# A change to a kernel

A Trainium2 kernel in raw Bass. Each change is traced through the code before it is run; then its result is given, and at the end why.

## The inputs

The reference program's inputs, by name, type and shape:

~~~text
x: float32 [16, 256, 512]
ctx_2048: float32 [16, 256, 512]
L0_attn_W_Q: float32 [16, 512, 128]
L0_attn_W_K: float32 [16, 512, 128]
L0_attn_W_V: float32 [16, 512, 128]
L0_attn_W_O: float32 [16, 128, 512]
L0_attn_b_Q: float32 [16, 128]
L0_attn_b_K: float32 [16, 128]
L0_attn_b_V: float32 [16, 128]
L0_attn_b_O: float32 [512]
L0_xattn_Wh: float32 [4, 128, 128]
L0_xattn_wg_w: float32 [512, 512]
L0_xattn_wo_w: float32 [512, 512]
L0_xattn_gn_gamma: float32 [512]
L0_xattn_gn_beta: float32 [512]
L0_ffn_w1: float32 [1408, 512]
L0_ffn_w2: float32 [1408, 512]
L0_ffn_w3: float32 [512, 1408]
~~~

## The kernel

This version passes the check below. Parts that the changes do not touch are left out, as marked.

~~~python
from contextlib import ExitStack
import concourse.bass as bass
from concourse import mybir
F32 = mybir.dt.float32
F32R = mybir.dt.float32r
ACT = mybir.ActivationFunctionType
ALU = mybir.AluOpType
AX_X = mybir.AxisListType.X
P = 128
BATCH, SEQ, DIM = 16, 256, 512
HEADS, DH = 16, 128
CH = DIM // P
TPB = SEQ // P
# ... lines 14 to 18 left out
KEYS = P + SEQ
# ... lines 20 to 22 left out
XH = DIM // DH
# ... lines 24 to 26 left out
ABS_COLS = DIM * FF // P // (GROUPS * BATCH)
# ... lines 28 to 31 left out
def after(events):
    return events + 1
class Batch:
    def __init__(self, c, it=0, hg=0):
# ... lines 36 to 38 left out
        self.index = 2 * it + c
        at = c if isinstance(it, int) else None
        self.first, self.second, self.last = (at == 0), (at == 1), (at == BATCH - 1)
        self.all = BATCH * hg + self.index
        self.start = isinstance(self.all, int) and self.all < 2
        self.end = self.last and isinstance(hg, int) and hg == GROUPS - 1
    def next(self):
        return Batch(0, 0, self.hg + 1) if self.last else Batch(self.c + 1, self.it, self.hg)
    def prev(self):
        return Batch(BATCH - 1, 0, self.hg - 1) if self.first else Batch(self.c - 1, self.it, self.hg)
def over_batches(eng, body):
    body(Batch(0))
    with eng.Fori(0, (BATCH - 2) // 2) as it:
        body(Batch(1, it))
        body(Batch(2, it))
    body(Batch(BATCH - 1))
# ... lines 55 to 77 left out
def decoder_kernel(nc, t, out):
    with ExitStack() as ctx:
        def sb(name, shape, dt=F32, scope=ctx):
            return scope.enter_context(nc.sbuf_tensor(name, shape, dt))
        def sem(name):
            return ctx.enter_context(nc.semaphore(name))
# ... lines 84 to 86 left out
        acc = sb("acc", [P, TILES, DIM])
        ident = sb("ident", [P, P])
        mask = sb("mask", [P, SEQ])
        bias_all = sb("bias_all", [P, GROUPS * 3 * GH])
        bo_rows = sb("bo_rows", [P, DIM])
# ... lines 92 to 99 left out
        phase_a = ExitStack()
# ... lines 101 to 103 left out
        x_raw = sb("x_raw", [P, 2, CH * SEQ], F32, phase_a)
        x_hi = sb("x_hi", [P, 2, CH, SEQ], F32R, phase_a)
        x_lo = sb("x_lo", [P, 2, CH, SEQ], F32R, phase_a)
        q_hi = sb("q_hi", [P, SEQ], F32R, phase_a)
        q_lo = sb("q_lo", [P, SEQ], F32R, phase_a)
        k_hi = sb("k_hi", [P, SEQ], F32R, phase_a)
        k_lo = sb("k_lo", [P, SEQ], F32R, phase_a)
        v_hi = sb("v_hi", [P, 2, TPB, GH * DH], F32R, phase_a)
        v_lo = sb("v_lo", [P, 2, TPB, GH * DH], F32R, phase_a)
        z_hi = sb("z_hi", [P, 2, GH, SEQ], F32R, phase_a)
        z_lo = sb("z_lo", [P, 2, GH, SEQ], F32R, phase_a)
        probs = sb("probs", [P, KEYS], F32, phase_a)
        pt_hi = sb("pt_hi", [P, KEYS], F32R, phase_a)
        pt_lo = sb("pt_lo", [P, KEYS], F32R, phase_a)
        negmax = sb("negmax", [P, TPB], F32, phase_a)
        rowsum = sb("rowsum", [P, TPB], F32, phase_a)
        inv = sb("inv", [P, TPB], F32, phase_a)
        w_abs = sb("w_abs", [P, 2, 3 * ABS_COLS], F32, phase_a)
        phase_a.close()
        cross = ExitStack()
        ctx_raw = sb("ctx_raw", [P, 2, CH * SEQ], F32, cross)
        ctx_hi = sb("ctx_hi", [P, 2, CH, SEQ], F32R, cross)
        ctx_lo = sb("ctx_lo", [P, 2, CH, SEQ], F32R, cross)
        xn = sb("xn", [P, 2, TPB, DIM], F32, cross)
        xt_hi = sb("xt_hi", [P, 2, CH, SEQ], F32R, cross)
        xt_lo = sb("xt_lo", [P, 2, CH, SEQ], F32R, cross)
        a_hi = sb("a_hi", [P, XH, KEYS], F32R, cross)
        a_lo = sb("a_lo", [P, XH, KEYS], F32R, cross)
        ones_r = sb("ones_r", [P, P], F32R, cross)
        wh_hi = sb("wh_hi", [P, XH, DH], F32R, cross)
        wh_lo = sb("wh_lo", [P, XH, DH], F32R, cross)
        cross_1 = ExitStack()
# ... lines 136 to 161 stand in the diff
        f_raw = sb("f_raw", [P, RING, 512], F32, ffn)
        f_neg = sb("f_neg", [P, 2, 512], F32, ffn)
        f_w = sb("f_w", [P, 3 * FC, 512], F32R, ffn)
        xn2 = sb("xn2", [P, 2, TPB, DIM], F32, ffn)
        xt2_hi = sb("xt2_hi", [P, 2, CH, SEQ], F32R, ffn)
        xt2_lo = sb("xt2_lo", [P, 2, CH, SEQ], F32R, ffn)
        sig = sb("sig", [P, 2, 512], F32, ffn)
        hid = sb("hid", [P, 2, 512], F32, ffn)
        hid_hi = sb("hid_hi", [P, 2, 512], F32R, ffn)
        hid_lo = sb("hid_lo", [P, 2, 512], F32R, ffn)
        y3 = sb("y3", [P, 4, DIM], F32, ffn)
        ffn.close()
        def bias_of(b, kind, h):
            column = (b.hg * 3 + kind) * GH + h
            return bias_all[:, column:column + 1] if isinstance(column, int) else bias_all[:, bass.ds(column, 1)]
        UNIT_V, UNIT_QK, UNIT_O = 0, 4, 12
        def unit_qk(kind, h):
            return UNIT_QK + 2 * h + kind
        s_const = sem("s_const")
        s_primed = sem("s_primed")
        s_wdma = [sem(f"s_wdma{i}") for i in range(RING)]
        s_xdma = [sem(f"s_xdma{i}") for i in range(2)]
        s_accin = [sem(f"s_accin{i}") for i in range(2)]
        progress = (s_bias, s_whi, s_wlo, s_x, s_q, s_k, s_v, s_o, s_scores, s_pt, s_z,
         s_qhi, s_khi, s_vhi, s_exp, s_pthi, s_zhi,
         s_max, s_qlo, s_klo, s_vlo, s_inv, s_norm, s_ptlo, s_zlo, s_acc, s_xhi) = tuple(
            sem(n) for n in
            "s_bias s_whi s_wlo s_x s_q s_k s_v s_o s_scores s_pt s_z "
            "s_qhi s_khi s_vhi s_exp s_pthi s_zhi "
# ... lines 191 to 197 stand in the diff
                 "s_g s_ghi s_glo s_whsplit s_wh s_araw s_ahi s_alo s_back s_xv s_xvhi s_xvlo s_xo s_gate s_relu "
                 "s_yc s_ys s_wy s_wyt s_wythi s_wytlo s_xout s_res s_gohi s_golo s_abs s_ones "
                 "s_tot s_totps s_thr s_neg s_fw s_up s_sig s_hid s_hhi s_hlo s_down s_y3 s_y3n s_yout").split()
        (s_bo, s_bn, s_aggr, s_var, s_rdev, s_mean, s_xn, s_xt, s_xthi, s_xtlo, s_ctxhi, s_ctxlo, s_xq, s_xqhi, s_xqlo, s_xs,
         s_g, s_ghi, s_glo, s_whsplit, s_wh, s_araw, s_ahi, s_alo, s_back, s_xv, s_xvhi, s_xvlo, s_xo, s_gate,
         s_relu, s_yc, s_ys, s_wy, s_wyt, s_wythi, s_wytlo, s_xout, s_res, s_gohi, s_golo, s_abs, s_ones,
         s_tot, s_totps, s_thr, s_neg, s_fw, s_up, s_sig, s_hid, s_hhi, s_hlo, s_down, s_y3, s_y3n,
         s_yout) = later = tuple(sem(n) for n in names)
        block = ctx.enter_context(nc.Block())
        @block.sync
        def _(sp):
            def load_w(hg, u):
                if not (isinstance(hg, int) and hg * UNITS + u < RING):
                    sp.wait_ge(s_wlo, after(hg * UNITS + u - RING + 1))
                sp.dma_start(w_raw[:, u % RING, :], pick(t["w_attn"].rearrange("u p n -> p u n"), hg * UNITS + u)
                             ).then_inc(s_wdma[u % RING], 16)
            def load_abs(b):
                if not b.start:
                    sp.wait_ge(s_abs, after(b.all - 1))
                sp.dma_start(w_abs[:, b.slot, :], pick(t["w_abs"].rearrange("b p n -> p b n"), b.all)
                             ).then_inc(s_absdma[b.slot], 16)
            def load_residual(b):
                if not b.start:
                    sp.wait_ge(s_accin[b.slot], 16 * b.half)
                sp.dma_start(pick(acc, TPB * b.index, TPB), pick(t["x"], TPB * b.index, TPB)
                             ).then_inc(s_accin[b.slot], 16)
            def load_x(b, residual):
                if not b.start:
                    sp.wait_ge(s_x, after(b.all - 1))
                sp.dma_start(x_raw[:, b.slot, :], pick(t["xT"].rearrange("b p n -> p b n"), b.index)
# ... lines 228 to 230 left out
            def inner_x(hg, residual):
                with sp.Fori(0, (BATCH - 2) // 2) as it:
# ... lines 233 to 240 left out
                load_x(Batch(1, 0, hg + 1), False)
                for u in range(RING, UNITS):
                    load_w(hg + 1, u)
                load_abs(Batch(1, 0, hg + 1))
            load_x(Batch(0), False)
            for u in range(2):
                load_w(0, u)
            for dst, src in ((bias_all, "biases"), (ident, "identity"), (mask, "causal"), (bo_rows, "b_o")):
                sp.dma_start(dst[:, :], t[src]).then_inc(s_const, 16)
                if src == "biases":
                    load_w(0, 2)
                    load_w(0, 3)
            load_residual(Batch(0))
            sp.wait_ge(s_primed, 2)
            for u in range(RING, UNITS):
                load_w(0, u)
                if u == 9:
                    load_x(Batch(1), True)
            load_abs(Batch(0))
            load_abs(Batch(1))
            inner_x(0, True)
            ahead(0)
            with sp.Fori(1, GROUPS - 1) as hg:
                inner_x(hg, False)
                ahead(hg)
            inner_x(GROUPS - 1, False)
            sp.wait_ge(s_acc, after(GROUPS * TILES))
            for dst, src in ((wx_raw, "w_head"), (decay, "decay")):
                sp.dma_start(dst[:, :, :], t[src]).then_inc(s_const2, 16)
            def load_ctx(n, b):
                if not isinstance(n, int) or n >= 2:
# ... lines 272 to 287 stand in the diff
            sp.wait_ge(s_res, after(TILES))
            for u in range(3 * FC):
                if u >= RING:
                    sp.wait_ge(s_fw, after(u - RING + 1))
                sp.dma_start(f_raw[:, u % RING, :], t["w_ffn"][u, :, :]).then_inc(s_fdma[u % RING], 16)
            def store(p):
                for k in range(4):
                    sp.wait_ge(s_y3n, after(4 * p + k + 1))
                    sp.dma_start(pick(out, 4 * p + k), y3[:, k, :]).then_inc(s_yout, 16)
            with sp.Fori(0, PAIRS) as p:
                store(p)
            sp.wait_ge(s_yout, after(16 * TILES))
        @block.gpsimd
        def _(pool):
            for group in progress, later:
                for s in group:
                    pool.sem_inc(s, 1)
                pool.sem_inc(s_primed, 1)
            def split_x(b):
                pool.wait_ge(s_xdma[b.slot], (PAIRS * b.hg + b.half + 1) * 16)
                if not b.start:
                    pool.wait_ge(s_k, after(GH * (b.all - 1)))
                hi = x_hi[:, b.slot, :, :].rearrange("p c n -> p (c n)")
                pool.nop(nofuse=True)
                nc.gpsimd.tensor_copy(hi, x_raw[:, b.slot, :]).then_inc(s_xhi, 1)
                pool.wait_ge(s_xhi, after(b.all + 1))
                nc.gpsimd.tensor_tensor(out=x_lo[:, b.slot, :, :].rearrange("p c n -> p (c n)"),
                                        in0=x_raw[:, b.slot, :], in1=hi.bitcast(F32),
                                        op=ALU.subtract).then_inc(s_x, 1)
            def add_bo(b):
                pool.wait_ge(s_accin[b.slot], 16 * (b.half + 1))
                for tt in range(TPB):
                    a = pick(acc, TPB * b.index + tt)
                    nc.gpsimd.tensor_tensor(out=a, in0=a, in1=bo_rows[:, :], op=ALU.add).then_inc(s_bo, 1)
            def group_0(b):
                if b.first:
                    pool.wait_ge(s_const, 64)
                    pool.wait_ge(s_x, after(1))
                add_bo(b)
                if not b.last:
                    split_x(b.next())
            over_batches(pool, group_0)
            with pool.Fori(1, GROUPS) as hg:
                split_x(Batch(0, 0, hg))
                with pool.Fori(0, (BATCH - 2) // 2) as it:
                    split_x(Batch(1, it, hg))
                    split_x(Batch(2, it, hg))
                split_x(Batch(BATCH - 1, 0, hg))
            pool.wait_ge(s_acc, after(GROUPS * TILES))
            for constant, value in ((power_all[:, :, :], -0.5), (power[:, :, :], -0.5),
                                    (ones_r[:, :].bitcast(F32), 1.0), (zeros[:, :], 0.0)):
                nc.gpsimd.memset(constant, value).then_inc(s_ones, 1)
            def inverse_root(n, k, count, out_ap):
                pool.wait_ge(s_var, after(n + 1))
                nc.gpsimd.tensor_tensor(out=out_ap, in0=variance[:, k:k + count, :], in1=power[:, 0:count, :],
                                        op=ALU.pow).then_inc(s_rdev, 1)
            def stat_column(which, tile, count, column):
                st = stats[which][:, tile:tile + count, :] if isinstance(tile, int) else \
                    stats[which][:, bass.ds(tile, count), :]
                return st[:, :, column:column + 1]
            def ctx_split(n, b):
                pool.wait_ge(s_ctxhi, after(n + 1))
                nc.gpsimd.tensor_tensor(out=ctx_lo[:, b.slot, :, :].rearrange("p c n -> p (c n)"),
# ... lines 351 to 363 stand in the diff
                    inverse_root(n + k, 2 + k % 2, 1, rdev[:, k % 2:k % 2 + 1, :])
                    if more and k < 2:
                        ctx_split(2 * p + BATCH + 2 + k, Batch(2 + k, p))
                for k in range(4):
                    inverse_root(n + 4 + k, k % 2, 1, stat_column(1, 4 * p + k, 1, 1))
            with pool.Fori(0, PAIRS - 1) as p:
                pass_2(p, True)
            pass_2(PAIRS - 1, False)
            with pool.Fori(0, PAIRS) as p:
                for k in range(0, 4, 2):
                    inverse_root(1 + 2 * TILES + 2 * p + k // 2, k, 2, rdev[:, k:k + 2, :])
        @block.tensor
        def _(pe):
            def mm3(out_ap, left, right, first, last):
                (lh, ll), (rh, rl) = left, right
                pe.matmul(out_ap, lh, rh, start=first, stop=False, skip_group_check=True)
                pe.matmul(out_ap, lh, rl, start=False, stop=False, skip_group_check=True)
                return pe.matmul(out_ap, ll, rh, start=False, stop=last, skip_group_check=True)
            def project(ps, kind, h, b, done):
                u = unit_qk(kind, h)
                for c in range(CH):
                    w = [x[:, u, c * DH:(c + 1) * DH] for x in (w_hi, w_lo)]
                    x = [x[:, b.slot, c, :] for x in (x_hi, x_lo)]
                    mm = mm3(ps[:, 0:SEQ], w, x, c == 0, c == CH - 1)
                mm.then_inc(done, 1)
            def queries_keys(b, h, part):
                if b.first:
                    pe.wait_ge(s_wlo, after(b.hg * UNITS + unit_qk(part, h) + 1))
                if h == 0 and part == 0:
                    pe.wait_ge(s_x, after(b.all + 1))
                project(ps_k if part else ps_q, part, h, b, s_k if part else s_q)
            def values(b, tt, part):
# ... lines 396 to 399 left out
                for c in HALVES[part]:
                    if b.first:
# ... lines 402 to 404 left out
                    mm = mm3(ps_v[:, :], x, w, c == 0, c == CH - 1)
# ... lines 406 to 421 left out
            def mix(b, h):
# ... lines 423 to 427 left out
                for kt in range(TPB):
                    v = [x[:, b.slot, kt, h * DH:(h + 1) * DH] for x in (v_hi, v_lo)]
                    p = [x[:, 0:SEQ] if kt == 0 else x[:, SEQ:KEYS] for x in (pt_hi, pt_lo)]
                    mm = mm3(ps_z[:, kt * P:SEQ], v, p, kt == 0, kt == TPB - 1)
                mm.then_inc(s_z, 1)
            def outputs(b, tt, part):
# ... lines 434 to 437 left out
                for h in HALVES[part]:
                    if b.first:
# ... lines 440 to 451 left out
            def attend(b):
                for h in range(GH):
# ... lines 454 to 458 left out
                    for part in range(2):
                        if h < TPB and not (b.start and b.first):
# ... lines 461 to 470 left out
            def transpose_rows(rows, slot, base):
                for c in range(CH):
                    for tt in range(TPB):
                        mm = pe.transpose(bank[base + c // 2][:, c % 2 * SEQ + tt * P:c % 2 * SEQ + (tt + 1) * P],
# ... lines 475 to 477 left out
            pe.wait_ge(s_const2, 32)
            for h in range(XH):
# ... lines 480 to 486 left out
            def cross_rows(b):
                pe.wait_ge(s_xn, after(b.index + 1))
                pe.wait_ge(s_xtlo, after(b.index))
                transpose_rows(xn, b.slot, 0)
            def cross_queries(b):
                pe.wait_ge(s_xtlo, after(b.index + 1))
                pe.wait_ge(s_xqlo, after(b.index))
                for h in range(XH):
                    g = [x[:, h, :] for x in (g_hi, g_lo)]
                    x = [x[:, b.slot, h, :] for x in (xt_hi, xt_lo)]
                    mm = mm3(bank[2 + h // 2][:, h % 2 * SEQ:(h % 2 + 1) * SEQ], g, x, True, True)
                mm.then_inc(s_xq, 1)
            def cross_scores(b):
                pe.wait_ge(s_xqlo, after(b.index + 1))
                pe.wait_ge(s_ctxlo, after(b.index + 1))
                for h in range(XH):
                    for kt in range(TPB):
                        c = [x[:, b.slot, h, kt * P:(kt + 1) * P] for x in (ctx_hi, ctx_lo)]
                        q = [x[:, b.slot, h, kt * P:SEQ] for x in (xq_hi, xq_lo)]
                        mm = mm3(bank[4 + h][:, kt * SEQ:kt * SEQ + SEQ - kt * P], c, q, False, b.last)
                mm.then_inc(s_xs, 1)
            cross_rows(Batch(0))
            for h in range(XH):
# ... lines 510 to 512 left out
            def pass_1(b):
                if not b.last:
                    cross_rows(b.next())
                cross_queries(b)
                if not b.first:
                    cross_scores(b.prev())
            over_batches_1(pe, pass_1)
            def cross_values(p, j, tt):
                pe.wait_ge(s_ctxlo, after(2 * p + BATCH + j + 1))
                for h in range(XH):
# ... lines 523 to 529 left out
            def cross_mix(p, st):
                for h in range(XH):
# ... lines 532 to 535 left out
                    if st == 1:
                        a = [x[:, h, SEQ:KEYS] for x in (a_hi, a_lo)]
# ... lines 538 to 543 left out
            def gate_rows(p, k, parts=range(2)):
# ... lines 545 to 549 left out
                for c in [c for part in parts for c in HALVES[part]]:
                    x = [x[:, k // 2, c, k % 2 * P:(k % 2 + 1) * P] for x in (xt_hi, xt_lo)]
                    mm = mm3(bank[0], x, [x[:, 0, c, :] for x in (wgo_hi, wgo_lo)], c == 0, c == CH - 1)
                if parts[-1] == 1:
                    mm.then_inc(s_gate, 1)
            def turn_wy(p, k):
                pe.wait_ge(s_wy, after(4 * p + k + 1))
                for c in range(CH):
                    mm = pe.transpose(bank[2 + k % 2][:, c * P:(c + 1) * P], gate[:, k, c * P:(c + 1) * P],
                                      ident[:, :])
                mm.then_inc(s_wyt, 1)
            def cross_output(p, k):
# ... lines 562 to 564 left out
                elif k:
                    pe.wait_ge(s_res, after(4 * p + k - 1))
                for c in range(CH):
                    mm = mm3(bank[1 - k % 2], [x[:, k % 2, c, :] for x in (wyt_hi, wyt_lo)],
                             [x[:, 1, c, :] for x in (wgo_hi, wgo_lo)], c == 0, c == CH - 1)
# ... lines 570 to 584 left out
            pe.wait_ge(s_golo, after(1))
            def pass_2(p, more):
# ... lines 587 to 610 left out
                pe.wait_ge(s_golo, after(2))
# ... lines 612 to 627 left out
            def up(p, f, first):
                if first:
# ... lines 630 to 634 left out
                for m in range(2):
                    for c in range(CH):
                        w = f_w[:, 3 * f + m, c * P:(c + 1) * P]
                        for i, x in enumerate((xt2_hi, xt2_lo)):
                            mm = pe.matmul(bank[f % 2 * 2 + m].rearrange("p (j n) -> p j n", j=2), w, x[:, :, c, :],
                                           start=(c == 0 and i == 0), stop=(c == CH - 1 and i == 1),
                                           skip_group_check=True)
                mm.then_inc(s_up, 1)
            def down(p, f, first):
                if first:
# ... lines 645 to 657 left out
            def pass_3(p, first, more):
                for f in range(FC):
                    up(p, f, first)
# ... lines 661 to 663 left out
                    if f >= 1:
                        down(p, f - 1, first)
# ... lines 666 to 668 left out
                down(p, FC - 1, first)
# ... lines 670 to 675 left out
        def _(act):
            def split_w(hg, u):
                act.wait_ge(s_wdma[u % RING], (hg * (UNITS // RING) + u // RING + 1) * 16)
                if not isinstance(hg, int) or hg:
                    if u >= UNIT_O:
                        act.wait_ge(s_o, after(hg * TILES))
                    elif UNIT_V <= u < UNIT_V + CH:
# ... lines 683 to 685 left out
                nc.scalar.copy(w_hi[:, u, :], w_raw[:, u % RING, :]).then_inc(s_whi, 1)
            def qk_hi(b, h, part):
# ... lines 688 to 690 left out
                nc.scalar.activation((k_hi if part else q_hi)[:, :], (ps_k if part else ps_q)[:, 0:SEQ],
                                     ACT.Identity, bias=bias_of(b, part, h)
                                     ).then_inc(s_khi if part else s_qhi, 1)
            def v_split(b, tt):
                act.wait_ge(s_v, after(TPB * b.all + tt + 1))
                nc.scalar.copy(v_hi[:, b.slot, tt, :], ps_v[:, :]).then_inc(s_vhi, 1)
# ... lines 697 to 703 left out
            def pt_split(b, h):
                n = GH * b.all + h
                act.wait_ge(s_pt, after(n + 1))
                nc.scalar.copy(pt_hi[:, :], ps_pt[:, 0:KEYS]).then_inc(s_pthi, 1)
            def z_split(b, h):
# ... lines 709 to 711 left out
                nc.scalar.activation(z_hi[:, b.slot, h, :], ps_z[:, 0:SEQ], ACT.Identity,
# ... lines 713 to 721 left out
            nc.scalar.copy(x_hi[:, 0, :, :].rearrange("p c n -> p (c n)"), x_raw[:, 0, :]).then_inc(s_xhi, 1)
# ... lines 723 to 732 left out
            def attend(b):
                for h in range(GH):
# ... lines 735 to 740 left out
                    for u in SPLIT_FIRST[h] if b.first else ():
                        split_w(b.hg, u)
                    for u in SPLIT_LAST[h] if b.last and not b.end else ():
# ... lines 744 to 746 left out
                    z_split(b, h)
                    if h == 1:
                        sum_abs(b)
            over_groups(act, attend)
            act.wait_ge(s_acc, after(GROUPS * TILES))
            act.wait_ge(s_const2, 32)
            def ctx_split(n, b):
                act.wait_ge(s_ctxdma[b.slot], (n // 2 + 1) * 16 if isinstance(n, int) else
                            (b.half + 1) * 16 if n is b.index else (b.half + 1 + PAIRS) * 16)
                nc.scalar.copy(ctx_hi[:, b.slot, :, :].rearrange("p c n -> p (c n)"), ctx_raw[:, b.slot, :]
                               ).then_inc(s_ctxhi, 1)
            def split_banks(hi, base, done):
                nc.scalar.copy(hi, psum[:, base:base + 2, :]).then_inc(done, 1)
            def xt_split(n, slot, base):
                act.wait_ge(s_xt, after(n + 1))
                split_banks(xt_hi[:, slot, :, :].rearrange("p (a c) n -> p a (c n)", a=2), base, s_xthi)
            def xq_split(b):
                act.wait_ge(s_xq, after(b.index + 1))
                if not b.start:
                    act.wait_ge(s_xs, after(b.index - 1))
                split_banks(xq_hi[:, b.slot, :, :].rearrange("p (a h) n -> p a (h n)", a=2), 2, s_xqhi)
            act.wait_ge(s_g, after(1))
            nc.scalar.copy(g_hi[:, :, :].rearrange("p h e -> p (h e)"), bank[2]).then_inc(s_ghi, 1)
            nc.scalar.copy(wh_hi[:, :, :].rearrange("p h e -> p (h e)"), wx_raw[:, 0, :]).then_inc(s_whsplit, 1)
            xt_split(0, 0, 0)
            def pass_1(b):
                if not b.start:
                    act.wait_ge(s_xs, after(b.index - 1))
                ctx_split(b.index, b)
                if not b.last:
                    if not b.first:
# ... lines 778 to 783 stand in the diff
            act.wait_ge(s_xq, after(BATCH - 1))
            xt_split(BATCH, 0, 0)
            act.wait_ge(s_xs, after(BATCH))
            ctx_split(BATCH + 1, Batch(1))
            act.wait_ge(s_araw, after(3))
            nc.scalar.copy(a_hi[:, :, :], a_raw[:, :, :]).then_inc(s_ahi, 1)
            def xv_split(p, j, tt):
                act.wait_ge(s_xv, after(4 * p + 2 * j + tt + 1))
                act.wait_ge(s_xo, after(2 * p))
                nc.scalar.copy(xv_hi[:, tt, :, j, :], bank[2 + tt].rearrange("p (h e) -> p h e", h=XH)
                               ).then_inc(s_xvhi, 1)
            def keep_rows(n, rows, j, p):
                act.wait_ge(s_xn, after(n + 1))
                nc.scalar.copy(pick(acc, 4 * p + 2 * j, TPB), rows[:, j, :, :]).then_inc(s_back, 1)
# ... lines 798 to 804 stand in the diff
                act.wait_ge(s_xout, after(4 * p + k - 1) if k else after(4 * p))
                nc.scalar.copy(wyt_hi[:, k % 2, :, :].rearrange("p c n -> p (c n)"), bank[2 + k % 2]
                               ).then_inc(s_wythi, 1)
            for tt in range(TPB):
                xv_split(0, 0, tt)
# ... lines 810 to 821 stand in the diff
                        act.wait_ge(s_xv, after(4 * p + 2 * j + 2))
                        ctx_split(2 * p + BATCH + 2 + j, Batch(2 + j, p))
                relu(p, 0)
                if more:
                    xv_split(p + 1, 0, 0)
                    xv_split(p + 1, 0, 1)
                relu(p, 1)
                if more:
                    xt_split(2 * p + BATCH + 2, 0, 2)
                    keep_rows(2 * p + BATCH + 2, xn, 0, p + 1)
                relu(p, 2)
                if more:
                    xv_split(p + 1, 1, 0)
                    xv_split(p + 1, 1, 1)
                wyt_split(p, 0)
                relu(p, 3)
                for k in range(1, 4):
                    wyt_split(p, k)
                if more:
                    xt_split(2 * p + BATCH + 3, 1, 2)
                    keep_rows(2 * p + BATCH + 3, xn, 1, p + 1)
            with act.Fori(0, PAIRS - 1) as p:
                pass_2(p, True)
            pass_2(PAIRS - 1, False)
            def xt2_split(p, j):
                act.wait_ge(s_xt, after(2 * p + 2 * BATCH + j + 1))
                split_banks(xt2_hi[:, j, :, :].rearrange("p (a c) n -> p a (c n)", a=2), 2 - 2 * j, s_xthi)
            def hidden(p, f):
                n = FC * p + f
                act.wait_ge(s_up, after(n + 1))
                act.wait_ge(s_hid, after(n - min(f, 1)))
# ... lines 853 to 855 left out
                nc.scalar.copy(hid_hi[:, f % 2, :], hid[:, f % 2, :]).then_inc(s_hhi, 1)
# ... lines 857 to 871 left out
        def _(dve):
            def split_w(hg, u):
                dve.wait_ge(s_whi, after(hg * UNITS + u + 1))
                nc.vector.tensor_tensor(out=w_lo[:, u, :], in0=w_raw[:, u % RING, :],
                                        in1=w_hi[:, u, :].bitcast(F32), op=ALU.subtract).then_inc(s_wlo, 1)
            def low(out_ap, ps, bias_ap, hi_ap, done):
                nc.vector.scalar_tensor_tensor(out=out_ap, in0=ps, scalar=bias_ap, in1=hi_ap.bitcast(F32),
                                               op0=ALU.add, op1=ALU.subtract).then_inc(done, 1)
            def qk_lo(b, h, part):
                n = GH * b.all + h
                dve.wait_ge(s_khi if part else s_qhi, after(n + 1))
                low((k_lo if part else q_lo)[:, :], (ps_k if part else ps_q)[:, 0:SEQ], bias_of(b, part, h),
                    (k_hi if part else q_hi)[:, :], s_klo if part else s_qlo)
            def v_split(b, tt):
                dve.wait_ge(s_vhi, after(TPB * b.all + tt + 1))
                nc.vector.tensor_tensor(out=v_lo[:, b.slot, tt, :], in0=ps_v[:, :],
                                        in1=v_hi[:, b.slot, tt, :].bitcast(F32),
                                        op=ALU.subtract).then_inc(s_vlo, 1)
            def row_max(b, h):
# ... lines 891 to 893 left out
                for qt in range(TPB):
                    s = ps_s[:, qt * P:qt * P + (qt + 1) * P]
                    nc.vector.tensor_tensor_reduce(s, s, mask[:, SEQ - (qt + 1) * P:SEQ], -SCALE, 3e38,
# ... lines 897 to 905 left out
            def pt_split(b, h):
                n = GH * b.all + h
                dve.wait_ge(s_pthi, after(n + 1))
                nc.vector.tensor_tensor(out=pt_lo[:, :], in0=ps_pt[:, 0:KEYS], in1=pt_hi[:, :].bitcast(F32),
                                        op=ALU.subtract).then_inc(s_ptlo, 1)
            def z_split(b, h):
                n = GH * b.all + h
                dve.wait_ge(s_zhi, after(n + 1))
                low(z_lo[:, b.slot, h, :], ps_z[:, 0:SEQ], bias_of(b, 2, h), z_hi[:, b.slot, h, :], s_zlo)
            def add_output(b, tt):
                n = TPB * b.index + tt
# ... lines 917 to 929 left out
            def row_stats_1(b, tt):
                dve.wait_ge(s_acc, after(TPB * b.all + tt + 1))
                dve.nop(nofuse=True)
                nc.vector.bn_stats(bn_raw[:, tt, :], pick(acc, TPB * b.index + tt)).then_inc(s_bn, 1)
            def keep_stats_1(b):
                n = TPB * b.index
# ... lines 936 to 944 left out
            nc.vector.tensor_tensor(out=x_lo[:, 0, :, :].rearrange("p c n -> p (c n)"), in0=x_raw[:, 0, :],
                                    in1=x_hi[:, 0, :, :].rearrange("p c n -> p (c n)").bitcast(F32),
                                    op=ALU.subtract).then_inc(s_x, 1)
# ... lines 948 to 957 left out
            def attend(b):
                for h in range(GH):
                    row_max(b, h)
                    if isinstance(b.hg, int) and b.hg == GROUPS - 1 and not b.first:
                        if 1 <= h <= TPB:
                            row_stats_1(b.prev(), h - 1)
                        elif h == GH - 1:
                            keep_stats_1(b.prev())
                    if b.first and not (h == 0 and b.start):
                        for u in SPLIT_FIRST[h - 1] if h else SPLIT_LAST[GH - 1]:
                            split_w(b.hg, u)
                    if b.last and h and not b.end:
# ... lines 970 to 979 left out
                    if h < TPB:
                        if not (b.start and b.first):
                            add_output(b.prev(), h)
                    elif not b.end:
# ... lines 984 to 994 left out
            def minus(out_ap, a, hi, done):
                nc.vector.tensor_tensor(out=out_ap, in0=a, in1=hi.bitcast(F32), op=ALU.subtract).then_inc(done, 1)
# ... lines 997 to 1006 left out
            def normal_rows(which, tile, rows, slot):
                for tt in range(TPB):
                    st = pick(stats[which], tile + tt)
                    last = nc.vector.tensor_scalar(rows[:, slot, tt, :], pick(acc, tile + tt), st[:, 0:1], st[:, 1:2],
                                                   ALU.subtract, ALU.mult)
                last.then_inc(s_xn, 1)
            def norm_1(b):
                if not b.start:
                    dve.wait_ge(s_xt, after(b.index - 1))
                normal_rows(0, TPB * b.index, xn, b.slot)
            def xt_low(n, slot, base, hi, lo):
                dve.wait_ge(s_xthi, after(n + 1))
                minus(lo[:, slot, :, :].rearrange("p (a c) n -> p a (c n)", a=2), psum[:, base:base + 2, :],
                      hi[:, slot, :, :].rearrange("p (a c) n -> p a (c n)", a=2), s_xtlo)
            def xq_low(b):
                dve.wait_ge(s_xqhi, after(b.index + 1))
                minus(xq_lo[:, b.slot, :, :].rearrange("p (a h) n -> p a (h n)", a=2), psum[:, 2:4, :],
                      xq_hi[:, b.slot, :, :].rearrange("p (a h) n -> p a (h n)", a=2), s_xqlo)
# ... lines 1025 to 1030 left out
            for i, sign in enumerate((0.5, -0.5)):
                nc.vector.tensor_scalar(thr[:, i, :], bank[3][:, 0:3], 1.0 / (DIM * FF), 1e-8, ALU.mult, ALU.add
# ... lines 1033 to 1038 left out
            minus(g_lo[:, :, :].rearrange("p h e -> p (h e)"), bank[2],
# ... lines 1040 to 1042 left out
            minus(wh_lo[:, :, :].rearrange("p h e -> p (h e)"), wx_raw[:, 0, :],
                  wh_hi[:, :, :].rearrange("p h e -> p (h e)"), s_wh)
            def pass_1(b):
                if not b.last:
                    xt_low(b.next().index, b.next().slot, 0, xt_hi, xt_lo)
                xq_low(b)
                if isinstance(b.index, int) and b.index >= BATCH - 2:
                    dve.wait_ge(s_xt, after(b.index + 1))
                    normal_rows(0, TPB * b.slot, xn, b.slot)
                else:
                    norm_1(b.next().next())
            over_batches_1(dve, pass_1)
            dve.wait_ge(s_xs, after(BATCH))
            nc.vector.tensor_tensor(out=a_raw[:, :, :], in0=psum[:, 4:8, 0:KEYS], in1=decay[:, :, :],
                                    op=ALU.mult).then_inc(s_araw, 1)
            dve.wait_ge(s_araw, after(1))
            flat = a_raw[:, :, :].rearrange("p h n -> p (h n)")
            nc.vector.scalar_tensor_tensor(out=flat, in0=flat, scalar=-1.0, in1=flat, op0=ALU.mult, op1=ALU.max
                                           ).then_inc(s_araw, 1)
            dve.wait_ge(s_araw, after(2))
            nc.vector.tensor_scalar(flat, flat, 1.0, None, ALU.max).then_inc(s_araw, 1)
            def norm_2(p, j):
                n = 2 * p + j
                dve.wait_ge(s_xt, after(n + BATCH - 1))
                dve.wait_ge(s_back, after(n - 1))
                normal_rows(0, TPB * n, xn, j)
            def xv_low(p, j, tt):
                dve.wait_ge(s_xvhi, after(4 * p + 2 * j + tt + 1))
                minus(xv_lo[:, tt, :, j, :], bank[2 + tt].rearrange("p (h e) -> p h e", h=XH),
                      xv_hi[:, tt, :, j, :], s_xvlo)
            xt_low(BATCH, 0, 0, xt_hi, xt_lo)
            for tt in range(TPB):
                xv_low(0, 0, tt)
            for tt in range(TPB):
# ... lines 1077 to 1087 stand in the diff
                return psum[:, 4 + 2 * (k % 2):6 + 2 * (k % 2), :].rearrange(
                    "p a (h j e) -> p (a h) j e", h=2, j=2)[:, :, k // 2, :]
            def group_stats(p, k):
                dve.wait_ge(s_xo, after(2 * p + k % 2 + 1))
                row_variance(8 * p + N1 + k, 8 * p + S1 + k, 2, 2 + k % 2, [group(p, k)], GN_EPS)
            def group_norm(p, k):
                y = y_raw[:, k % 2, :]
                nc.vector.scalar_tensor_tensor(out=y.rearrange("p (h e) -> p h e", h=XH), in0=group(p, k),
                                               scalar=bn[:, 2 + k % 2, 0:1],
                                               in1=gamma[:, :].rearrange("p (h e) -> p h e", h=XH),
                                               op0=ALU.subtract, op1=ALU.mult).then_inc(s_yc, 1)
                dve.wait_ge(s_yc, after(4 * p + k + 1))
                dve.wait_ge(s_rdev, after(8 * p + S1 + k + 1))
                nc.vector.scalar_tensor_tensor(out=y, in0=y, scalar=rdev[:, k % 2, 0:1], in1=beta[:, :],
                                               op0=ALU.mult, op1=ALU.add).then_inc(s_ys, 1)
            def gated(p, k):
                dve.wait_ge(s_relu, after(4 * p + k + 1))
                dve.wait_ge(s_ys, after(4 * p + k + 1))
                nc.vector.tensor_tensor(out=gate[:, k, :], in0=gate[:, k, :], in1=y_raw[:, k % 2, :],
                                        op=ALU.mult).then_inc(s_wy, 1)
            def wyt_low(p, k):
                dve.wait_ge(s_wythi, after(4 * p + k + 1))
                minus(wyt_lo[:, k % 2, :, :].rearrange("p c n -> p (c n)"), bank[2 + k % 2],
                      wyt_hi[:, k % 2, :, :].rearrange("p c n -> p (c n)"), s_wytlo)
            def residual(p, k):
                tile = 4 * p + k
                dve.wait_ge(s_back, after(2 * p + k // 2 + 1))
                dve.wait_ge(s_xout, after(tile + 1))
                a = pick(acc, tile)
                nc.vector.tensor_tensor(out=a, in0=bank[1 - k % 2], in1=a, op=ALU.add).then_inc(s_res, 1)
# ... lines 1118 to 1168 left out
            def ternary(u):
# ... lines 1170 to 1174 left out
                nc.vector.scalar_tensor_tensor(out=f_w[:, u, :], in0=f_raw[:, u % RING, :],
                                               scalar=thr[:, 0, m:m + 1], in1=f_neg[:, u % 2, :],
                                               op0=ALU.is_gt, op1=ALU.subtract).then_inc(s_fw, 1)
# ... lines 1178 to 1183 left out
            def hidden_low(p, f):
                dve.wait_ge(s_hhi, after(FC * p + f + 1))
                minus(hid_lo[:, f % 2, :], hid[:, f % 2, :], hid_hi[:, f % 2, :], s_hlo)
# ... lines 1187 to 1196 left out
            def last_rows(p, k):
                dve.wait_ge(s_rdev, after(2 * p + S2 + k // 2 + 1))
                for i in range(k, k + 2):
                    nc.vector.tensor_scalar(y3[:, i, :], y3[:, i, :], bn[:, i, 0:1], rdev[:, i, 0:1],
                                            ALU.subtract, ALU.mult).then_inc(s_y3n, 1)
            xt_low(2 * BATCH, 0, 2, xt2_hi, xt2_lo)
            xt_low(2 * BATCH + 1, 1, 0, xt2_hi, xt2_lo)
            def pass_3(p, first, more):
                if first:
                    for u in range(3):
                        ternary(u)
                for f in range(FC):
                    if first and f + 1 < FC:
# ... lines 1210 to 1213 left out
                    if not first and f < 4:
# ... lines 1215 to 1228 left out
def kernel(**inputs):
# ... lines 1230 to 1235 left out
    for g in range(GROUPS):
        hs = range(g * GH, (g + 1) * GH)
        q = [i["L0_attn_W_Q"][h].reshape(CH, P, DH).transpose(1, 0, 2).reshape(P, 512) for h in hs]
        k = [i["L0_attn_W_K"][h].reshape(CH, P, DH).transpose(1, 0, 2).reshape(P, 512) for h in hs]
        v = _np.concatenate([i["L0_attn_W_V"][h].reshape(CH, P, 1, DH) for h in hs], axis=2).reshape(CH, P, GH * DH)
# ... lines 1241 to 1243 left out
    gam = 1.0 - 2.0 ** (-5.0 - _np.arange(XH))
    expo = _np.arange(SEQ)[None, :] - _np.arange(SEQ)[:, None]
    full = _np.where(expo <= 0, gam[:, None, None] ** _np.minimum(expo, 0), 0.0)
    full = (full / _np.sqrt(full.sum(-1))[:, None, :] / _np.sqrt(float(DH))).transpose(2, 0, 1)
    by_chunks = lambda w: w.reshape(CH, P, -1).transpose(1, 0, 2)
    w1, w2, w3 = (i[f"L0_ffn_w{n}"] for n in (1, 2, 3))
    w_ffn = _np.stack([w1.reshape(FC, P, CH, P).transpose(0, 3, 2, 1).reshape(FC, P, 512),
                       w2.reshape(FC, P, CH, P).transpose(0, 3, 2, 1).reshape(FC, P, 512),
                       w3.T.reshape(FC, P, DIM)], axis=1)
    wh = i["L0_xattn_Wh"]
    in_rows = lambda v: _np.broadcast_to(v, (P, DIM))
    arrays = {
        "xT": i["x"].reshape(BATCH, SEQ, CH, P).transpose(0, 3, 2, 1).reshape(BATCH, P, CH * SEQ),
        "x": i["x"].reshape(TILES, P, DIM).transpose(1, 0, 2),
# ... lines 1258 to 1260 left out
        "ctxT": i["ctx_2048"].reshape(BATCH, SEQ, CH, P).transpose(0, 3, 2, 1).reshape(BATCH, P, CH * SEQ),
# ... lines 1262 to 1264 left out
        "gamma": in_rows(i["L0_xattn_gn_gamma"]),
        "beta": in_rows(i["L0_xattn_gn_beta"]),
        "w_gate": by_chunks(i["L0_xattn_wg_w"]),
        "w_out": by_chunks(i["L0_xattn_wo_w"]),
# ... lines 1269 to 1281 left out
    out = nc.dram_tensor("out_0", (BATCH, SEQ, DIM), F32, kind="ExternalOutput").ap()
# ... lines 1283 to 1285 left out
~~~

## The check

Each version is built for the chip and then run in the instruction-level simulator with its race detector on. The run must end, and the outputs must be finite and agree with the reference within bounds. A version can fail by a data race, a semaphore race, a deadlock, NaN or inf, wrong values, a read of memory that it has not written, or a refusal by the build. The simulator fills memory that was never written with NaN and refuses most reads of bytes that still belong to an earlier tile.

## Change 1, to the kernel above

~~~diff
--- before.py
+++ after.py
@@ -136,26 +136,28 @@
         wtot = sb("wtot", [P, 3], F32, cross_1)
         zeros = sb("zeros", [P, P], F32, cross_1)
         power_all = sb("power_all", [P, TILES, 1], F32, cross_1)
+        xq_hi = sb("xq_hi", [P, 2, XH, SEQ], F32R, cross_1)
+        xq_lo = sb("xq_lo", [P, 2, XH, SEQ], F32R, cross_1)
         wx_raw = sb("wx_raw", [P, 2, XH * DH], F32, cross_1)
         decay = sb("decay", [P, XH, KEYS], F32, cross_1)
         a_raw = sb("a_raw", [P, XH, KEYS], F32, cross_1)
         g_hi = sb("g_hi", [P, XH, DH], F32R, cross_1)
         g_lo = sb("g_lo", [P, XH, DH], F32R, cross_1)
-        xq_hi = sb("xq_hi", [P, 2, XH, SEQ], F32R, cross_1)
-        xq_lo = sb("xq_lo", [P, 2, XH, SEQ], F32R, cross_1)
         cross_1.close()
         cross_2 = ExitStack()
-        wgo_hi = sb("wgo_hi", [P, 2, CH, DIM], F32R, cross_2)
-        wgo_lo = sb("wgo_lo", [P, 2, CH, DIM], F32R, cross_2)
-        gamma = sb("gamma", [P, DIM], F32, cross_2)
-        beta = sb("beta", [P, DIM], F32, cross_2)
         xv_hi = sb("xv_hi", [P, TPB, XH, 2, DH], F32R, cross_2)
         xv_lo = sb("xv_lo", [P, TPB, XH, 2, DH], F32R, cross_2)
         gate = sb("gate", [P, 4, DIM], F32, cross_2)
-        wgo_raw = gate
         y_raw = sb("y_raw", [P, 2, DIM], F32, cross_2)
         wyt_hi = sb("wyt_hi", [P, 2, CH, P], F32R, cross_2)
         wyt_lo = sb("wyt_lo", [P, 2, CH, P], F32R, cross_2)
+        gamma = sb("gamma", [P, DIM], F32, cross_2)
+        beta = sb("beta", [P, DIM], F32, cross_2)
+        wgo_hi = sb("wgo_hi", [P, 2, CH, DIM], F32R, cross_2)
+        unsplit = ExitStack()
+        wgo_raw = sb("wgo_raw", [P, 2, CH, DIM], F32, unsplit)
+        unsplit.close()
+        wgo_lo = sb("wgo_lo", [P, 2, CH, DIM], F32R, cross_2)
         cross_2.close()
         cross.close()
         ffn = ExitStack()
@@ -191,7 +193,8 @@
             "s_max s_qlo s_klo s_vlo s_inv s_norm s_ptlo s_zlo s_acc s_xhi".split())
         s_out = sem("s_out")
         s_ctxdma = [sem(f"s_ctxdma{i}") for i in range(2)]
-        s_const2, s_gdma, s_odma = (sem(n) for n in "s_const2 s_gdma s_odma".split())
+        s_const2, s_gdma = (sem(n) for n in "s_const2 s_gdma".split())
+        s_wgo = [sem(f"s_wgo{i}") for i in range(2)]
         s_absdma = [sem(f"s_absdma{i}") for i in range(2)]
         s_fdma = [sem(f"s_fdma{i}") for i in range(RING)]
         names = ("s_bo s_bn s_aggr s_var s_rdev s_mean s_xn s_xt s_xthi s_xtlo s_ctxhi s_ctxlo s_xq s_xqhi s_xqlo s_xs "
@@ -272,16 +275,19 @@
                     sp.wait_ge(s_ctxlo, after(n - 1))
                 sp.dma_start(ctx_raw[:, b.slot, :], pick(t["ctxT"].rearrange("b p n -> p b n"), b.index)
                              ).then_inc(s_ctxdma[b.slot], 16)
-            over_batches(sp, lambda b: load_ctx(b.index, b))
+            def pass_1(b):
+                load_ctx(b.index, b)
+                if b.first:
+                    sp.dma_start(wgo_raw[:, 0, :, :], t["w_gate"]).then_inc(s_wgo[0], 16)
+                elif b.last:
+                    sp.dma_start(wgo_raw[:, 1, :, :], t["w_out"]).then_inc(s_wgo[1], 16)
+            over_batches(sp, pass_1)
             load_ctx(BATCH, Batch(0))
             load_ctx(BATCH + 1, Batch(1))
             sp.wait_ge(s_xs, after(BATCH))
             sp.wait_ge(s_alo, after(1))
             for dst, src in ((gamma, "gamma"), (beta, "beta")):
                 sp.dma_start(dst[:, :], t[src]).then_inc(s_gdma, 16)
-            sp.dma_start(wgo_raw[:, :, :], t["w_gate"]).then_inc(s_gdma, 16)
-            sp.wait_ge(s_golo, after(1))
-            sp.dma_start(wgo_raw[:, :, :], t["w_out"]).then_inc(s_odma, 16)
             with sp.Fori(0, PAIRS - 1) as p:
                 load_ctx(2 * p + BATCH + 2, Batch(2, p))
                 load_ctx(2 * p + BATCH + 3, Batch(3, p))
@@ -351,13 +357,22 @@
                                         in0=ctx_raw[:, b.slot, :],
                                         in1=ctx_hi[:, b.slot, :, :].rearrange("p c n -> p (c n)").bitcast(F32),
                                         op=ALU.subtract).then_inc(s_ctxlo, 1)
+            def wgo_split(i):
+                pool.wait_ge(s_gohi, after(i + 1))
+                nc.gpsimd.tensor_tensor(out=wgo_lo[:, i, :, :], in0=wgo_raw[:, i, :, :],
+                                        in1=wgo_hi[:, i, :, :].bitcast(F32), op=ALU.subtract).then_inc(s_golo, 1)
             pool.wait_ge(s_ones, after(2))
             pool.wait_ge(s_var, after(1))
             nc.gpsimd.tensor_tensor(out=stats[0][:, :, 1:2], in0=stats[0][:, :, 1:2], in1=power_all[:, :, :],
                                     op=ALU.pow).then_inc(s_rdev, 1)
-            over_batches(pool, lambda b: ctx_split(b.index, b))
+            def pass_1(b):
+                ctx_split(b.index, b)
+                if b.first:
+                    wgo_split(0)
+            over_batches(pool, pass_1)
             ctx_split(BATCH, Batch(0))
             ctx_split(BATCH + 1, Batch(1))
+            wgo_split(1)
             def pass_2(p, more):
                 n = 1 + 8 * p
                 for k in range(4):
@@ -778,6 +793,11 @@
                         act.wait_ge(s_xq, after(b.index))
                     xt_split(b.next().index, b.next().slot, 0)
                 xq_split(b)
+                if b.first:
+                    wgo_split(0)
+            def wgo_split(i):
+                act.wait_ge(s_wgo[i], 16)
+                nc.scalar.copy(wgo_hi[:, i, :, :], wgo_raw[:, i, :, :]).then_inc(s_gohi, 1)
             over_batches_1(act, pass_1)
             act.wait_ge(s_xs, after(BATCH - 1))
             ctx_split(BATCH, Batch(0))
@@ -798,7 +818,6 @@
             def relu(p, k):
                 act.wait_ge(s_gate, after(4 * p + k + 1))
                 act.wait_ge(s_wyt, after(4 * p))
-                act.wait_ge(s_golo, after(2))
                 nc.scalar.activation(gate[:, k, :], bank[0], ACT.Relu).then_inc(s_relu, 1)
             def wyt_split(p, k):
                 act.wait_ge(s_wyt, after(4 * p + k + 1))
@@ -810,12 +829,9 @@
             keep_rows(BATCH, xn, 0, 0)
             for tt in range(TPB):
                 xv_split(0, 1, tt)
-            act.wait_ge(s_gdma, 48)
-            nc.scalar.copy(wgo_hi[:, 0, :, :], wgo_raw[:, :, :]).then_inc(s_gohi, 1)
             xt_split(BATCH + 1, 1, 0)
             keep_rows(BATCH + 1, xn, 1, 0)
-            act.wait_ge(s_odma, 16)
-            nc.scalar.copy(wgo_hi[:, 1, :, :], wgo_raw[:, :, :]).then_inc(s_gohi, 1)
+            wgo_split(1)
             def pass_2(p, more):
                 if more:
                     for j in range(2):
@@ -1077,11 +1093,8 @@
                 xv_low(0, 1, tt)
             dve.wait_ge(s_ahi, after(1))
             minus(a_lo[:, :, :], a_raw[:, :, :], a_hi[:, :, :], s_alo)
-            dve.wait_ge(s_gohi, after(1))
-            minus(wgo_lo[:, 0, :, :], wgo_raw[:, :, :], wgo_hi[:, 0, :, :], s_golo)
             xt_low(BATCH + 1, 1, 0, xt_hi, xt_lo)
-            dve.wait_ge(s_gohi, after(2))
-            minus(wgo_lo[:, 1, :, :], wgo_raw[:, :, :], wgo_hi[:, 1, :, :], s_golo)
+            dve.wait_ge(s_gdma, 32)
             N1 = TILES
             S1 = 1
             def group(p, k):
~~~

### Trace

1. The hunks, in order.
- Allocation: `xq_hi`, `xq_lo` move ahead of `wx_raw` in `cross_1`. `cross_2` is reordered. `wgo_raw` stops aliasing `gate` and becomes a `[P, 2, CH, DIM]` tensor in scope `unsplit`, closed just before `wgo_lo` is allocated.
- Semaphores: `s_odma` goes, `s_wgo[0..1]` arrive.
- Sync queue: `w_gate` is loaded after `load_ctx` of batch 0, `w_out` after that of batch 15. The two late loads and the `s_golo` wait go.
- GpSimd: new `wgo_split(i)` writes `wgo_lo[:, i]`, called after `ctx_split` of batch 0 and after `ctx_split(BATCH + 1)`.
- ScalarE: new `wgo_split(i)` writes `wgo_hi[:, i]`, called at batch 0 of pass 1. `relu` loses its `s_golo` wait. The waits on `s_gdma` 48 and `s_odma` 16 go, and `wgo_split(1)` takes the place of the second copy.
- VectorE: two `s_gohi` waits and two `minus` go, and `dve.wait_ge(s_gdma, 32)` arrives.

2. Byte layout per partition, counted from the common start B of `cross_1` and `cross_2`. The kernel's close-and-reallocate pattern gives both scopes the same start. XH = 4, CH = 4, KEYS = 384, TILES = 32.
- `cross_1`: `wtot` 12, `zeros` 512, `power_all` 128, about 0.7 KiB; `xq_hi` 8192, `xq_lo` 8192, ending near 17.0K bytes; `wx_raw` 4096, `decay` 6144, `a_raw` 6144, `g_hi` 2048, `g_lo` 2048. The end is about 37,516 plus padding.
- `cross_2`: `xv_hi` 0–8192, `xv_lo` to 16384, `gate` to 24576, `y_raw` to 28672, `wyt_hi` to 32768, `wyt_lo` to 36864, `gamma` to 38912, `beta` to 40960, `wgo_hi` to 57344, `wgo_raw` and `wgo_lo` both 57344–73728.
- The old total of `cross_2` was also 73728, so nothing grows.

3. Do the early loads hit live `cross_1` data? `wgo_hi` starts at 40960, above 37,516, so neither it nor `wgo_raw` overlaps `cross_1`. They overlap `phase_a` tensors. The sync queue passes `sp.wait_ge(s_acc, after(GROUPS * TILES))` before `pass_1`, and ScalarE and GpSimd hold the same wait. The already existing loads of `wx_raw`, `decay` and `ctx_raw` land in `phase_a` bytes behind that same line, after the last output has been added into `acc`. The `w_gate` load is covered by it.

4. New overlaps between `cross_2` and `cross_1`.
- `xv_hi` and `xv_lo` now lie over `wtot`, `zeros`, `power_all`, `xq_hi` and most of `xq_lo`. The first `xv_split` follows `act.wait_ge(s_xs, after(BATCH))`, which fires on the last `cross_scores` matmul, the final reader of `xq`. The Trainium skill, page "TensorE: Matmul & The Clock Gate", states that matmuls finish in program order. The first `xv_low` follows `dve.wait_ge(s_xs, after(BATCH))`. The readers of `power_all` and `zeros` feed `normal_rows` and the score banks, which precede `s_xs`.
- `gate` (16384–24576) covers the tail of `xq_lo`, `wx_raw` and the head of `decay`. `relu` comes after `act.wait_ge(s_araw, after(3))`, so the read of `decay` is complete.
- `y_raw` (24576–28672) covers `decay` and `a_raw` (about 27.3K–33.4K). `group_norm` follows `group_stats`, which waits on `s_xo`; `cross_mix` reads `a_lo`, so it stands behind `s_alo`, the last read of `a_raw`. Its wait lines are left out.
- `wyt_hi` is written behind `s_wyt`, later on the same chain. `wyt_lo` and `gamma` cover `g_hi`, `g_lo`; the `gamma` load waits on `s_xs` after(16) and `s_alo` after(1).

5. Half 0, run by hand. The DMA raises `s_wgo[0]` to 16; these semaphores are outside the primed groups, so they start at 0 and the wait for 16 is exact, one DMA each. ScalarE copies into `wgo_hi[:, 0]` and `s_gohi` goes from 1 to 2. GpSimd waits for after(1) = 2, then subtracts, and `s_golo` goes from 1 to 2. TensorE's `pe.wait_ge(s_golo, after(1))` precedes `gate_rows`. The ScalarE `wgo_split` is defined below `pass_1` but above the call `over_batches_1(act, pass_1)`, so the name resolves. `over_batches_1` is left out; `b.first` is true only for an integer `it`, so the call occurs once.

6. Half 1. The `w_out` DMA writes 65536–73728, disjoint from half 0, which GpSimd has rewritten in place. ScalarE's `wgo_split(1)` waits for `s_wgo[1]` 16 and raises `s_gohi` to 3. GpSimd waits for after(2) = 3 and raises `s_golo` to 3, which matches `pe.wait_ge(s_golo, after(2))` ahead of `cross_output`. Can these increments arrive out of order? GpSimd's second subtract waits on the second copy, which ScalarE issues long after `s_xs` after(16); each threshold is met by one increment only.

7. The in-place subtract. `out=wgo_lo[:, i]` and `in0=wgo_raw[:, i]` are the same bytes with the same pattern, element for element. ScalarE's read of `wgo_raw[:, i]` completes before `s_gohi` fires, so the overwrite follows it. Under names: the DMA writes `wgo_raw` before both readers, GpSimd writes `wgo_lo[:, i]` before TensorE reads it, and half 1 still belongs to `wgo_raw` when it is read, since the half-0 write touches only 57344–65536. All operands are SBUF, and a GpSimd subtract into F32R with a bitcast `in1` has the form of `ctx_split`. The DMA is F32 to F32 and needs no cast; `by_chunks` gives `[P, CH, DIM]`, matching the slice.

8. Deadlock? GpSimd's `wgo_split(0)` blocks `ctx_split(1)`. ScalarE reaches its own `wgo_split(0)` after `xt_split(1)` and `xq_split(0)`, which need `s_xt` 2 rows and `s_xq` after(1). Those need `s_rdev` (GpSimd's `pow`, issued earlier), `s_xn`, `s_xtlo` and `g_lo`, none behind `s_ctxlo`. The `w_gate` DMA follows `load_ctx(0)`, which has no wait. GpSimd's `wgo_split(1)` blocks `inverse_root` of pass 2. ScalarE reaches `wgo_split(1)` after `xv_split(0, 1, tt)`, `xt_split(17)` and `keep_rows(17)`; these need `s_ctxlo` after(18), already issued by GpSimd, and VectorE's rows from pass 1, none behind the pass-2 `s_rdev`. No cycle forms.

9. Removed waits. `relu`'s `s_golo` wait protected `gate` as `wgo_raw`; the alias is gone. The sync wait on `s_golo` protected the reused staging buffer, now two halves. ScalarE's `s_gdma` 48 also ordered `gamma` and `beta` for VectorE through `s_gohi`; `dve.wait_ge(s_gdma, 32)` now does so directly, and 32 is the full count of the two remaining DMAs. Neighbours on GpSimd (`ctx_split`, `inverse_root`) share no written bytes with the new subtract.

10. Weighing. No certain fault appears: counts match, no cycle forms, space is unchanged. The riskiest new access is the GpSimd write of `wgo_lo[:, i]` over `wgo_raw[:, i]`, closed by `pool.wait_ge(s_gohi, after(i + 1))`. Next is the early `w_gate` DMA into `phase_a` bytes, closed by the `s_acc` wait. The version should pass.

Verdict before the run: it passes the check (chance of passing: 77 in 100).

### Result

The version passed the check.

## Why change 1 passed

A near version read memory that it had not written, or went out of bounds:

~~~text
RuntimeError: Attempt to read data for sbuf tensor a_raw (id: 57) accessed memory that's potentially conflicting with
  - xv_lo (line 81, 
~~~

From that version to this one:

~~~diff
--- before.py
+++ after.py
@@ -137,4 +137,6 @@
         zeros = sb("zeros", [P, P], F32, cross_1)
         power_all = sb("power_all", [P, TILES, 1], F32, cross_1)
+        xq_hi = sb("xq_hi", [P, 2, XH, SEQ], F32R, cross_1)
+        xq_lo = sb("xq_lo", [P, 2, XH, SEQ], F32R, cross_1)
         wx_raw = sb("wx_raw", [P, 2, XH * DH], F32, cross_1)
         decay = sb("decay", [P, XH, KEYS], F32, cross_1)
@@ -142,6 +144,4 @@
         g_hi = sb("g_hi", [P, XH, DH], F32R, cross_1)
         g_lo = sb("g_lo", [P, XH, DH], F32R, cross_1)
-        xq_hi = sb("xq_hi", [P, 2, XH, SEQ], F32R, cross_1)
-        xq_lo = sb("xq_lo", [P, 2, XH, SEQ], F32R, cross_1)
         cross_1.close()
         cross_2 = ExitStack()
~~~

The reordered `cross_2` reuses the bytes of `cross_1`, and `xv_hi`, `xv_lo` now come first, at offsets 0–8192 and 8192–16384. They are written early: VectorE runs `xv_low(0, 0, tt)` and `xv_low(0, 1, tt)` before `minus(a_lo[:, :, :], a_raw[:, :, :], a_hi[:, :, :], s_alo)`. The code therefore sets the rule: those 16384 bytes may hold only tensors whose last read precedes the first `xv_split` and `xv_low` writes.

Moving `xq_hi` and `xq_lo` ahead of `wx_raw` meets it. They span about 652–17036, their last reader is `cross_scores`, and the writers stand behind `act.wait_ge(s_xs, after(BATCH))` and `dve.wait_ge(s_xs, after(BATCH))`. `a_raw` moves to about 27276–33420, under `y_raw`, `wyt_hi` and the head of `wyt_lo`.

In the near version `a_raw` follows `wx_raw` (4096) and `decay` (6144) directly, at about 10892–17036, so its first 5492 bytes or so lie under `xv_lo`. The message names that pair; the one printed read of `a_raw` that follows the `xv_low` writes is VectorE's `minus`, later in program order. On a chip `a_lo` would be computed in part from `xv_lo` data (not run). The kernel before the change was protected by its old order: `wgo_hi` and the head of `wgo_lo` lay over `a_raw`, written only behind `s_gdma` 48, whose loads wait on `s_alo`.

The pass settles nothing about the chip.

The trace in hindsight. The forecast was right. Steps 2 and 4 decided it: they placed `xv_hi` and `xv_lo` over `xq_hi`, `xq_lo` and closed the overlap with the `s_xs` waits. Step 10 ranked the in-place GpSimd subtract riskiest and did not name the `xq` move as what keeps `a_raw` clear of `xv_lo`. Several steps rested on left-out lines: step 3 (the last `phase_a` readers behind `s_acc`), step 4 (`cross_mix` waits, readers of `zeros`), step 5 (`over_batches_1`), step 8 (TensorE and VectorE order). Step 2 inferred the common scope start. The run settles these for the simulator, along with the aliasing of `wgo_raw` and `wgo_lo`.

To carry over. When allocations are reordered in scopes that reuse the same SBUF bytes, lay out both scopes in bytes. For each tensor of the later scope, check that its first write to the shared bytes follows the last read of those bytes through every tensor of the earlier scope beneath it, including reads later in the same engine's program.
